# A change to a kernel

A Trainium2 kernel in Tile. Each change is traced through the code before it is run; then its result is given, and at the end why.

## The inputs

The reference program's inputs, by name, type and shape:

~~~text
x: float32 [4, 512, 256]
ctx_1024: float32 [4, 1601, 256]
L0_xattn_gamma_media: float32 [256]
L0_xattn_beta_media: float32 [256]
L0_xattn_gamma_lat: float32 [256]
L0_xattn_beta_lat: float32 [256]
L0_xattn_Wq: float32 [256, 1024]
L0_xattn_bq: float32 [1024]
L0_xattn_Wkv: float32 [256, 2048]
L0_xattn_bkv: float32 [2048]
L0_xattn_Wo: float32 [1024, 256]
L0_xattn_bo: float32 [256]
L0_ffn_w_router: float32 [256, 8]
L0_ffn_w1: float32 [8, 256, 1024]
L0_ffn_w2: float32 [8, 1024, 256]
L0_ffn_bias: float32 [1, 1, 256]
L1_xattn_Wq: float32 [256, 256]
L1_xattn_Wk: float32 [256, 256]
L1_xattn_Wv: float32 [256, 256]
L1_ffn_W1: float32 [8, 256, 1024]
L1_ffn_b1: float32 [8, 1024]
L1_ffn_W2: float32 [8, 1024, 256]
L1_ffn_b2: float32 [8, 256]
L1_ffn_Wr: float32 [256, 8]
L1_ffn_br: float32 [8]
~~~

## The kernel

This version passes the check below. Parts that the changes do not touch are left out, as marked.

~~~python
# ... lines 1 to 4 stand in the diff
from concourse._compat import with_exitstack
from concourse.masks import make_identity
F32 = mybir.dt.float32
I32 = mybir.dt.int32
AF = mybir.ActivationFunctionType
ALU = mybir.AluOpType
AX = mybir.AxisListType
PSUM = bass.MemoryType.PSUM
DRAM = bass.MemoryType.DRAM
P = 128
B, S, D = 4, 512, 256
M = 1601
NT = S // P
NX = B * NT
DC = D // P
# ... lines 20 to 22 left out
L = S + M
NJ = -(-L // P)
NM = -(-M // P)
TAIL = M - (NM - 1) * P
NB = -(-L // P)
# ... lines 28 to 30 left out
HG = P // DH1
E, FF = 8, 1024
FC = FF // P
CAP = 2 * B * S // E
SLOTS = E * CAP
CT = CAP // P
NOWHERE = 65536.0
T = B * S
G = 256
GR = G // P
# ... lines 41 to 47 stand in the diff
WIDE = WB2 + FC
def rows_of(i, n, tail):
    return tail if i == n - 1 else P
# ... lines 51 to 56 stand in the diff
    make_identity(nc, ident)
    flip = [0]
    def evacuate(dst, src):
# ... lines 60 to 64 left out
    def ln_moments(pool, src, n, tail=P, mv=None, some=None):
        if mv is None:
            mv = pool.tile([P, n, 2], F32, tag=f"mv{n}", name="mv")
            if tail < P:
                nc.vector.memset(mv, 1.0)
        for i in some or range(n):
            r = rows_of(i, n, tail)
            st = pool.tile([P, 6], F32, tag="bnst", name="st")
            nc.vector.bn_stats(st[:r], src[:r, i, :])
            nc.vector.bn_aggr(mv[:r, i, :], st[:r])
# ... lines 75 to 85 stand in the diff
        nc.vector.tensor_tensor(t, t, ve, ALU.mult)
        nc.vector.tensor_scalar(t, t, -0.5, 1.5, ALU.mult, ALU.add)
        nc.vector.tensor_tensor(rs, rs, t, ALU.mult)
        return mv, rs
    def ln_apply(dst, src, mv, rs, i, r=P):
        nc.vector.tensor_scalar(
            dst[:r, i, :], src[:r, i, :], mv[:r, i, 0:1], rs[:r, i : i + 1], ALU.subtract, ALU.mult
        )
    def layernorm(pool, dst, src, n):
        mv, rs = ln_stats(pool, src, n)
        for i in range(n):
            ln_apply(dst, src, mv, rs, i)
    def transposed(psum, tag, dst, src, n):
        for c in range(DC):
            tp = psum.tile([P, 4, P], F32, tag=tag, name="tp")
            for i in range(n):
                nc.tensor.transpose(tp[:, i, :], src[:, i, c * P : (c + 1) * P], ident)
            evacuate(dst[:, c, :], tp.rearrange("p i q -> p (i q)")[:, : n * P])
    x = [const.tile([P, NT, D], F32, name=f"x{b}") for b in range(B)]
# ... lines 105 to 107 left out
    slot_x = dram.tile([SLOTS, D], F32, name="slot_x")
    slot_y = dram.tile([SLOTS, D], F32, name="slot_y")
# ... lines 110 to 126 left out
    before = const.tile([P, P], F32, name="before")
# ... lines 128 to 139 left out
    slot = [const.tile([P, NX], I32, name=f"slot{k}") for k in range(2)]
    wr = const.tile([P, DC, E], F32, name="wr")
    bias = const.tile([P, D], F32, name="bias")
    def route(b, rt, psum, tag):
        xn = rt.tile([P, NT, D], F32, tag="xn", name="xn")
# ... lines 145 to 149 left out
        def spread(t):
            return t.unsqueeze(2).to_broadcast([P, NT, E])
# ... lines 152 to 155 left out
        def choose():
# ... lines 157 to 202 left out
            for k in range(2):
                off, at, mine = small("off"), small("at"), wide("mine")
                nc.vector.tensor_tensor(mine, hot[k], ps, ALU.mult)
                nc.vector.tensor_reduce(off, mine, AX.X, ALU.add)
                nc.vector.scalar_tensor_tensor(at, chosen[k], float(CAP), off, ALU.mult, ALU.add)
                nc.vector.tensor_scalar(off, off, float(CAP), NOWHERE, ALU.is_ge, ALU.mult)
                nc.vector.tensor_tensor(at, at, off, ALU.add)
                nc.vector.tensor_copy(slot[k][:, mine_b], at)
        def send():
            for t in range(NT):
                for k in range(2):
                    j = b * NT + t
                    nc.gpsimd.indirect_dma_start(
                        out=slot_x[:, :],
                        out_offset=bass.IndirectOffsetOnAxis(ap=slot[k][:, j : j + 1], axis=0),
                        in_=xn[:, t, :],
                        in_offset=None,
                        bounds_check=SLOTS - 1,
                        oob_is_err=False,
                    )
# ... lines 223 to 245 stand in the diff
                nc.vector.scalar_tensor_tensor(
                    xs, got[2 * t + k], prob[k][:, j : j + 1], xs, ALU.mult, ALU.add
                )
# ... lines 249 to 252 left out
    number_i = const.tile([P, NG], I32, name="number_i")
    nc.gpsimd.iota(number_i, pattern=[[1, NG]], base=0, channel_multiplier=0)
    number = const.tile([P, NG], F32, name="number")
    nc.vector.tensor_copy(number, number_i)
    full = const.tile([P, T // G], F32, name="full")
    nc.vector.tensor_scalar(full, number[:, : T // G], float(G), None, ALU.mult)
# ... lines 259 to 271 left out
    b2 = const.tile([E, D], F32, name="b2")
    def load_second():
        nc.sync.dma_start(wr2, a["Wr"].rearrange("(c p) e -> p c e", p=P))
        nc.sync.dma_start(rbias, a["br"].partition_broadcast(P))
        nc.sync.dma_start(b2, a["b2"])
    def clear_rows(empty):
        nc.gpsimd.memset(empty, 0.0)
        nc.gpsimd.memset(empty[:, :, D : D + 1], NOWHERE)
        for rows in (rows_a, rows_b):
            n = rows.shape[0]
            for i in range(0, n, 4 * P):
                some = rows[i : min(i + 4 * P, n), :]
                nc.sync.dma_start(
                    some.rearrange("(p r) d -> p r d", p=P), empty[:, : some.shape[0] // P, :]
                )
# ... lines 287 to 293 stand in the diff
                xb[:, t, :],
                mv[:, t, 0:1],
                rs[:, t : t + 1],
# ... lines 297 to 299 left out
            nc.vector.tensor_scalar(
                pay[:, t, D : D + 1], lane, float((b * NT + first + t) * P), None, ALU.add
            )
        xnT = two.tile([P, DC, n * P], F32, tag="xnT2", name="xnT2")
        yield
        transposed(psum, tag, xnT, pay, n)
        yield
        ps = psum.tile([P, n, E], F32, tag=tag, name="ps_l2")
# ... lines 308 to 316 left out
        def wide(name):
            return two.tile([P, n, E], F32, tag=name, name=name)
        def small(name):
# ... lines 320 to 326 stand in the diff
        nc.vector.tensor_tensor(lg, ps, rbias.unsqueeze(1).to_broadcast([P, n, E]), ALU.add)
        for t in range(n):
            nc.vector.max(top[:, t, :], lg[:, t, :])
# ... lines 330 to 341 stand in the diff
            cand, hk, ck = wide("cand2"), wide(f"hot2{k}"), small(f"ch2{k}")
            nc.vector.scalar_tensor_tensor(cand, rest, -64.0, iota[:, :n], ALU.mult, ALU.add)
            nc.vector.tensor_reduce(ck, cand, AX.X, ALU.min)
            nc.vector.tensor_tensor(hk, cand, spread(ck), ALU.is_equal)
            nc.vector.tensor_scalar(ck, ck, 64.0, None, ALU.add)
            nc.vector.tensor_tensor(rest, rest, hk, ALU.subtract)
            hot.append(hk)
            chosen.append(ck)
# ... lines 350 to 356 stand in the diff
            nc.vector.tensor_copy(earlier[:, t, :], taken2)
            nc.vector.tensor_tensor(taken2, taken2, cnt[:, t, :], ALU.add)
        ps = psum.tile([P, n, E], F32, tag=tag, name="ps_c2")
        flat = "p t e -> p (t e)"
        nc.tensor.matmul(
            ps.rearrange(flat), lhsT=before, rhs=cnt.rearrange(flat), start=True, stop=False
        )
# ... lines 364 to 370 stand in the diff
            off, place, at, out_of = small("off2"), wide("place"), small("at2"), small("out_of")
            nc.vector.tensor_tensor(place, hot[k], ps, ALU.mult)
            nc.vector.tensor_reduce(off, place, AX.X, ALU.add)
            if b < B - 1:
                for to, width, past in (
                    (place_a, G, ALU.is_ge),
                    (place_b, PLACES, ALU.is_lt),
                ):
                    nc.vector.tensor_scalar(out_of, off, float(G), NOWHERE, past, ALU.mult)
                    nc.vector.tensor_tensor(out_of, out_of, off, ALU.add)
                    nc.vector.scalar_tensor_tensor(
                        at, chosen[k], float(width), out_of, ALU.mult, ALU.add
                    )
                    nc.vector.tensor_copy(to[k][:, mine_b], at)
            else:
                nc.vector.scalar_tensor_tensor(
                    at, chosen[k], float(PLACES), off, ALU.mult, ALU.add
                )
# ... lines 389 to 394 stand in the diff
                    j = b * NT + first + t
                    nc.gpsimd.indirect_dma_start(
                        out=rows[:, :],
                        out_offset=bass.IndirectOffsetOnAxis(ap=at[k][:, j : j + 1], axis=0),
                        in_=pay[:, t, :],
                        in_offset=None,
# ... lines 401 to 425 stand in the diff
        rt = st.enter_context(tc.tile_pool(name="a_rt", bufs=1))
        two = st.enter_context(tc.tile_pool(name="a_two", bufs=2))
        ps_s = st.enter_context(tc.tile_pool(name="a_ps_s", bufs=1, space=PSUM))
        ps_t = st.enter_context(tc.tile_pool(name="a_ps_t", bufs=2, space=PSUM))
        ps_o = st.enter_context(tc.tile_pool(name="a_ps_o", bufs=1, space=PSUM))
# ... lines 431 to 438 left out
        ):
            for k, name in enumerate(names):
                nc.sync.dma_start(dst[:, k, :], a[name])
        nc.sync.dma_start(bo, a["bo"].partition_broadcast(P))
        kvin = one.tile([P, DC, NB, 4, 32], F32, name="kvin")
        nc.vector.memset(kvin[:, :, NB - 2 :, 3, :], 0.0)
        attns = [one.tile([P, LP], F32, name=f"attn{i}") for i in range(2)]
# ... lines 446 to 466 left out
        def keys_input(b, ctx_b):
            state = {}
# ... lines 469 to 472 left out
            def latents():
                state["lat"] = lat = one.tile([P, NT, D], F32, tag="lat", name="lat")
# ... lines 475 to 482 left out
            def group(src, n0, n, col, gb, tail, total):
                for c in range(DC):
                    tp = ps_t.tile([P, 4, P], F32, tag="t", name="tp")
# ... lines 486 to 493 left out
                    at = col
                    while at < col + width:
# ... lines 496 to 499 left out
                        if m <= 32:
                            to = kvin[:, c, c0, k, :m]
                        else:
                            to = kvin[:, c, c0 : c0 + m // 32, k, :]
                            of = of.rearrange("p (c i) -> p c i", i=32)
                        if c:
                            nc.scalar.activation(
# ... lines 507 to 510 left out
                                bias=gb[:, 1, c : c + 1],
# ... lines 512 to 645 left out
        ps = ps_t.tile([P, D], F32, tag="t", name="ps_bo")
# ... lines 647 to 663 left out
        later = [[] for _ in range(n_steps + 4)]
        tiles = {}
# ... lines 666 to 709 left out
                    tiles[n // 2, "of"] = (inv, h, b, t // 2)
# ... lines 711 to 717 left out
                    tiles["ps"] = ps_o.tile([P, 2 * P], F32, tag="o", name="ps_o")
# ... lines 719 to 722 left out
                            tiles["ps"],
                            tiles[p],
                            v_of[part],
                            tiles[p, "of"][1],
# ... lines 727 to 736 left out
                nc.scalar.copy(oT, tiles["ps"])
# ... lines 738 to 740 left out
    gat = ctx.enter_context(tc.tile_pool(name="gat", bufs=2 * NT))
# ... lines 742 to 746 left out
        w2 = wexp.tile([P, FC, D], F32, tag="w2", name="w2")
# ... lines 748 to 753 left out
    def keys_values(psum, tag, b, evacuate=evacuate):
# ... lines 755 to 785 left out
        steps = [lambda j0=j0: some_keys(0, j0) for j0 in range(0, M, 512)]
# ... lines 787 to 793 left out
    def expert(psum, pool, xT, w1, act):
        hT = pool.tile([P, FC, 512], F32, tag="hT", name="hT")
# ... lines 796 to 808 left out
        ps = psum.tile([P, D], F32, tag="y", name="ps_y")
# ... lines 810 to 818 left out
    with ExitStack() as st:
        two = st.enter_context(tc.tile_pool(name="b_two", bufs=2))
        rt = st.enter_context(tc.tile_pool(name="b_rt", bufs=1))
        ps_h = st.enter_context(tc.tile_pool(name="b_ps_h", bufs=3, space=PSUM))
        ps_y = st.enter_context(tc.tile_pool(name="b_ps_y", bufs=2, space=PSUM))
        ps_t = st.enter_context(tc.tile_pool(name="b_ps_t", bufs=2, space=PSUM))
        wexp = st.enter_context(tc.tile_pool(name="b_wexp", bufs=2))
# ... lines 826 to 831 left out
        kvs.append(run(keys_values(ps_h, "h", 1)))
        def gelu_tanh(dst, ps, f):
            nc.scalar.activation(dst, ps, AF.Gelu_apprx_tanh)
        def results(e, hT, w2):
            y = two.tile([P, CT, D], F32, tag="y", name="y")
            for t in range(CT):
                nc.vector.tensor_copy(y[:, t, :], expert_out(ps_y, hT, w2, t))
            nc.sync.dma_start(
                slot_y[e * CAP : (e + 1) * CAP, :].rearrange("(t p) d -> p t d", p=P), y
            )
        last = None
        for e in range(E):
            w1, w2 = w_next
            sx = two.tile([P, CT, D], F32, tag="sx", name="sx")
# ... lines 846 to 848 left out
            sxT = two.tile([P, DC, CAP], F32, tag="xT", name="sxT")
            transposed(ps_t, "t", sxT, sx, CT)
            hT = expert(ps_h, two, sxT, w1, gelu_tanh)
            if last:
                results(*last)
            last = (e, hT, w2)
# ... lines 855 to 861 stand in the diff
        two = st.enter_context(tc.tile_pool(name="c_two", bufs=2))
        six = st.enter_context(tc.tile_pool(name="c_six", bufs=6))
        ps_s = st.enter_context(tc.tile_pool(name="c_ps_s", bufs=3, space=PSUM))
        ps_o = st.enter_context(tc.tile_pool(name="c_ps_o", bufs=1, space=PSUM))
        ps_m = st.enter_context(tc.tile_pool(name="c_ps_m", bufs=1, space=PSUM))
        keyed = [one.tile([P, 2, M], F32, name=f"keyed{o}") for o in range(DC)]
        asked = [one.tile([P, 2, QH], F32, name=f"asked{i}") for i in range(3)]
        shift = [one.tile([P, 2, 2, P], F32, name=f"shift{i}") for i in range(2)]
        for t in shift + asked:
            nc.vector.memset(t, 0.0)
        for t in keyed:
            nc.scalar.activation(
                t, ones[:, 0:1].unsqueeze(1).to_broadcast([P, 2, M]), AF.Copy, scale=in_row[:, 0:1]
# ... lines 875 to 881 stand in the diff
            yield
            for o in range(DC):
                ps = ps_s.tile([P, 512], F32, tag="s", name="ps_q1")
# ... lines 885 to 893 left out
                yield
        units = []
        for b in range(B):
# ... lines 897 to 918 left out
        def maxima(u, g):
            b, o, f = units[u]
            t, k = divmod(g, HG)
            if g == 0:
                tops[u] = two.tile([P, 2, HG, HG], F32, tag="tops", name="tops")
            lo, hi = edges[k], edges[k + 1]
            q0 = f * QH + t * P
            pss = [ps_s.tile([P, 2, 512], F32, tag="s", name=f"ps_s{i}") for i in range(2)]
            for i in range(HG):
                rows = slice(i * DH1, (i + 1) * DH1)
                nc.tensor.matmul(
                    pss[i // 2][:, i % 2, : hi - lo],
                    lhsT=qTs[b][rows, o, q0 : q0 + P],
                    rhs=kvs[b][0][o][rows, lo:hi],
                    start=True,
                    stop=True,
                )
            for pair in range(2):
                nc.vector.tensor_reduce(
                    tops[u][:, t, 2 * pair : 2 * pair + 2, k],
                    pss[pair][:, :, : hi - lo],
                    AX.X,
                    ALU.max,
                )
# ... lines 943 to 952 left out
        def to_row(u):
            ps = ps_m.tile([P, 2, QH], F32, tag="m", name="ps_r")
            for pair in range(2):
                for t in range(2):
                    nc.tensor.transpose(
                        ps[:, pair, t * P : (t + 1) * P], shift[u % 2][:, t, pair, :], ident
                    )
            for r in (32, 96):
                nc.scalar.copy(asked[u % 3][r : r + 1], ps[r : r + 1])
# ... lines 962 to 984 left out
        def add_weights(u, j, pT):
            k = int(j in by_pool)
            if j in (0, by_pool[0]):
                return
            r = rows_of(j, NM, TAIL)
            to = sums[u, k][:r]
            (nc.gpsimd if k else nc.vector).tensor_tensor(to, to, pT[:r], ALU.add)
        def weigh(u, j, pT, ps):
            b, o, f = units[u]
            r = rows_of(j, NM, TAIL)
            for i in range(HG):
                h = o * HG + i
                pair, s = divmod(i, 2)
                nc.tensor.matmul(
# ... lines 999 to 1002 left out
                    stop=j == NM - 1,
                )
        def closing(u, ps):
            b, o, f = units[u]
            oT = two.tile([P, QH], F32, tag="oT", name="oT1")
            nc.scalar.copy(oT, ps)
            yield
            ps = ps_m.tile([P, QH], F32, tag="m", name="ps_n")
            for k in range(2):
                for i in range(HG):
                    pair, s = divmod(i, 2)
                    nc.tensor.matmul(
                        ps[i * DH1 : (i + 1) * DH1, :],
                        lhsT=ones[:, :DH1],
                        rhs=sums[u, k][:, s, pair * QH : (pair + 1) * QH],
# ... lines 1018 to 1024 stand in the diff
            ps = ps_m.tile([P, 2 * P + 2 * HG], F32, tag="m", name="tp_o")
            tp, tot = ps[:, : 2 * P], ps[:, 2 * P :]
            for t in range(2):
                nc.tensor.transpose(tp[:, t * P : (t + 1) * P], oT[:, t * P : (t + 1) * P], ident)
                nc.tensor.matmul(
                    tot[:, t * HG : (t + 1) * HG],
                    lhsT=by[:, t * P : (t + 1) * P],
                    rhs=ident[:, ::DH1],
# ... lines 1033 to 1039 stand in the diff
            nc.vector.tensor_tensor(
                got,
                tp.rearrange("p (h d) -> p h d", d=DH1),
                inv.unsqueeze(2).to_broadcast([P, 2 * HG, DH1]),
                ALU.mult,
            )
            xs = x[b][:, 2 * f : 2 * f + 2, o * P : (o + 1) * P]
            nc.vector.tensor_tensor(
                xs, xs, got.rearrange("p (t h) d -> p t (h d)", t=2), ALU.add
# ... lines 1049 to 1054 stand in the diff
            for k in range(count):
                put(step + k * every, lambda: next(gen, None))
# ... lines 1057 to 1080 stand in the diff
                    kvs.append(kv)
                    yield
                    for f in steps:
# ... lines 1084 to 1089 stand in the diff
            pass
# ... lines 1091 to 1132 stand in the diff
        two = st.enter_context(tc.tile_pool(name="d_two", bufs=2))
        three = st.enter_context(tc.tile_pool(name="d_three", bufs=3))
        four = st.enter_context(tc.tile_pool(name="d_four", bufs=4))
        five = st.enter_context(tc.tile_pool(name="d_five", bufs=5))
        ps_h = st.enter_context(tc.tile_pool(name="d_ps_h", bufs=3, space=PSUM))
        ps_y = st.enter_context(tc.tile_pool(name="d_ps_y", bufs=2, space=PSUM))
        ps_t = st.enter_context(tc.tile_pool(name="d_ps_t", bufs=2, space=PSUM))
        def told(rows, share_of):
            to = five.tile([P, GR], I32, tag="to", name="to")
            share = five.tile([P, GR], F32, tag="share", name="share")
            for r in range(GR):
# ... lines 1144 to 1157 stand in the diff
        def turned(rows, two=two):
            xT = two.tile([P, DC, G], F32, tag="xT2", name="xT2")
            tp = ps_t.tile([P, DC, GR, P], F32, tag="t", name="tp2")
            for c in range(DC):
                for r in range(GR):
                    nc.tensor.transpose(tp[:, c, r, :], rows[r][:, c * P : (c + 1) * P], ident)
            nc.vector.tensor_copy(xT, tp.rearrange("p c r q -> p c (r q)"))
            return xT
        def hidden(w, xT, two=two):
            hT = two.tile([P, FC, G], F32, tag="hT2", name="hT2")
            for f0 in range(0, FC, 2):
                ps = ps_h.tile([P, 2, G], F32, tag="h", name="ps_h2")
                for f in range(2):
                    for c in range(DC):
# ... lines 1172 to 1178 stand in the diff
                        )
                for f in range(2):
                    nc.scalar.activation(
# ... lines 1182 to 1188 stand in the diff
            ps = ps_y.tile([P, D], F32, tag="y", name="ps_y2")
            for f in range(FC):
# ... lines 1191 to 1218 stand in the diff
            ps = ps_t.tile([P, 2, E], F32, tag="t", name="ps_n")
            for k, t in enumerate((taken2, taken_a)):
                nc.tensor.matmul(ps[:, k, :], lhsT=ones, rhs=t, start=True, stop=True)
            ps_x = ps_t.tile([P, NX], F32, tag="t", name="ps_x")
            nc.tensor.matmul(ps_x, lhsT=ones, rhs=over, start=True, stop=True)
            count = one.tile([P, 2, E], F32, name="count")
            nc.vector.tensor_copy(count, ps)
            counts = one.tile([P, 2], F32, name="counts")
            nc.vector.tensor_reduce(counts[:, 1:], ps_x, AX.X, ALU.add)
            yield
            skip = one.tile([P, E], F32, name="skip")
            nc.vector.tensor_scalar(skip, count[:, 1, :], float(G), None, ALU.min)
            rest = one.tile([P, E], F32, name="rest")
            nc.vector.tensor_tensor(rest, count[:, 0, :], skip, ALU.subtract)
            steps = one.tile([P, E, T // G], F32, name="steps")
            nc.vector.tensor_tensor(
                steps, bc(rest, [P, E, T // G], 2), bc(full, [P, E, T // G], 1), ALU.is_gt
            )
            tiles = one.tile([P, E], F32, name="tiles")
            nc.vector.tensor_reduce(tiles, steps, AX.X, ALU.add)
            upto = one.tile([P, E], F32, name="upto")
            sums = one.tile([P, E, E], F32, name="sums")
# ... lines 1241 to 1257 left out
            mine = one.tile([P, NG, E], F32, name="mine2")
            nc.vector.tensor_scalar(mine, past, -1.0, 1.0, ALU.mult, ALU.add)
            nc.vector.tensor_tensor(mine[:, :, 1:], mine[:, :, 1:], past[:, :, : E - 1], ALU.mult)
            yield
            spent = one.tile([P, NG, E], F32, name="spent")
            x_at = one.tile([P, NG], F32, name="x_at")
            nc.vector.tensor_tensor(spent, past, bc(tiles, [P, NG, E], 1), ALU.mult)
            nc.vector.tensor_reduce(x_at, spent, AX.X, ALU.add)
            nc.vector.tensor_tensor(x_at, number, x_at, ALU.subtract)
            held = one.tile([P, NG], F32, name="held")
            nc.vector.tensor_scalar(held, which, float(E), float(G), ALU.is_lt, ALU.mult)
            nc.vector.tensor_tensor(x_at, x_at, held, ALU.mult)
            nc.vector.tensor_tensor(spent, mine, bc(skip, [P, NG, E], 1), ALU.mult)
            nc.vector.tensor_reduce(held, spent, AX.X, ALU.add)
            nc.vector.tensor_tensor(x_at, x_at, held, ALU.add)
            nc.vector.scalar_tensor_tensor(x_at, which, float(PLACES), x_at, ALU.mult, ALU.add)
            nc.vector.tensor_scalar(x_at, x_at, lane[:, 0:1], None, ALU.add)
            x_idx = one.tile([P, GR, NG], I32, name="x_idx")
            nc.vector.tensor_copy(x_idx[:, 0, :], x_at)
            for r in range(1, GR):
                nc.vector.tensor_scalar(x_at, x_at, float(P), None, ALU.add)
                nc.vector.tensor_copy(x_idx[:, r, :], x_at)
            state.update(mine=mine, w_idx=w_idx, x_idx=x_idx, counts=counts_i)
        state = {}
        def further_tile(i):
            rows = []
            for r in range(GR):
                got = three.tile([P, PAY], F32, tag=f"rows{r}", name=f"rows{r}")
                nc.gpsimd.indirect_dma_start(
                    out=got,
                    out_offset=None,
                    in_=rows_b[:, :],
                    in_offset=bass.IndirectOffsetOnAxis(
                        ap=state["x_idx"][:, r, i : i + 1], axis=0
                    ),
                    bounds_check=ROWS + G - 1,
# ... lines 1294 to 1302 stand in the diff
                bounds_check=E * P - 1,
                oob_is_err=False,
            )
            def share_of(to, weights):
# ... lines 1307 to 1320 stand in the diff
        next(rest)
        here = ready(*fetched.pop(0))
# ... lines 1323 to 1348 stand in the diff
                for t0 in range(0, NT, GR):
                    rows, acc = [], spare.tile([P, GR, D], F32, tag="acc", name="acc")
                    nc.vector.memset(acc, 0.0)
                    for r in range(GR):
                        j = b * NT + t0 + r
                        got = spare.tile([P, PAY], F32, tag=f"again{r}", name=f"again{r}")
                        nc.vector.memset(got, 0.0)
                        for of, at in ((rows_a, place_a), (rows_b, place_b)):
                            nc.gpsimd.indirect_dma_start(
                                out=got,
                                out_offset=None,
                                in_=of[:, :],
                                in_offset=bass.IndirectOffsetOnAxis(
                                    ap=at[0][:, j : j + 1], axis=0
                                ),
                                bounds_check=of.shape[0] - 1,
                                oob_is_err=False,
                            )
# ... lines 1367 to 1374 stand in the diff
                            nc.vector.scalar_tensor_tensor(
                                acc[:, r, :],
                                ps,
                                extra[:, b * NT + t0 + r, e : e + 1],
# ... lines 1379 to 1382 left out
                    for r in range(GR):
                        to = spare.tile([P, 1], I32, tag="to", name="to_t")
                        nc.vector.tensor_copy(to, rows[r][:, D : D + 1])
                        add_out(acc[:, r, :], to)
def _laid_out(inputs):
    import numpy as np
    def by_partition(v):
        return np.ascontiguousarray(np.asarray(v).reshape(-1, P).T)
    g = {k: np.asarray(v) for k, v in inputs.items()}
    bkv = g["L0_xattn_bkv"]
    a = {
# ... lines 1394 to 1414 left out
        "wall": np.concatenate(
# ... lines 1416 to 1420 left out
            axis=1,
# ... lines 1422 to 1443 left out
~~~

## The check

Each version is built for the chip and then run in the instruction-level simulator with its race detector on. The run must end, and the outputs must be finite and agree with the reference within bounds. A version can fail by a data race, a semaphore race, a deadlock, NaN or inf, wrong values, a read of memory that it has not written, or a refusal by the build. The simulator fills memory that was never written with NaN and refuses most reads of bytes that still belong to an earlier tile. Tile gives a tile its slot at its first write; tiles of one tag take their slots in the order in which the code first writes them, while other ready work may be reordered; a deadlock over slots is found when the kernel is built.

## Change 1, to the kernel above

~~~diff
--- before.py
+++ after.py
@@ -1,4 +1,4 @@
-from contextlib import ExitStack
+from contextlib import ExitStack, contextmanager
 import concourse.bass as bass
 import concourse.tile as tile
 from concourse import mybir
@@ -41,7 +41,7 @@
 PLACES = T + G
 ROWS = E * PLACES
 NG = (2 * T - 2 * G + E * (G - 1)) // G
-SURE = 12
+SURE = 13
 PAY = D + 1 + E
 WB1 = DC * FF
 WB2 = WB1 + FC * D
@@ -51,6 +51,27 @@
 @with_exitstack
 def xattn_ffn_twice(ctx: ExitStack, tc: tile.TileContext, a: dict, out: bass.AP):
     nc = tc.nc
+    @contextmanager
+    def in_order(*engines):
+        block = nc.cur_bb.bb
+        start = len(block.instructions)
+        yield
+        assert nc.cur_bb.bb is block
+        last = {}
+        for k, ins in enumerate(block.instructions):
+            if ins.engine not in {e.engine for e in engines}:
+                continue
+            if k >= start and ins.engine in last:
+                tc.add_manual_dep(
+                    ins,
+                    last[ins.engine].name,
+                    mybir.DependencyInfo(
+                        mybir.DependencyClass.NoSync, mybir.DependencyReason.DATA
+                    ),
+                    reason="in_order",
+                )
+            last[ins.engine] = ins
+    computing = (nc.tensor, nc.vector, nc.scalar, nc.gpsimd)
     const = ctx.enter_context(tc.tile_pool(name="const", bufs=1))
     dram = ctx.enter_context(tc.tile_pool(name="dram", bufs=1, space=DRAM))
     ident = const.tile([P, P], F32, name="ident")
@@ -75,11 +96,14 @@
         return mv
     def ln_stats(pool, src, n, tail=P):
         return ln_scale(pool, ln_moments(pool, src, n, tail), n)
-    def ln_scale(pool, mv, n):
+    def ln_root(pool, mv, n):
         ve = pool.tile([P, n], F32, tag=f"ve{n}", name="ve")
         nc.vector.tensor_scalar(ve, mv[:, :, 1], EPS, None, ALU.add)
         rs = pool.tile([P, n], F32, tag=f"rs{n}", name="rs")
         nc.scalar.activation(rs, ve, AF.Sqrt)
+        return ve, rs
+    def ln_scale(pool, mv, n, root=None):
+        ve, rs = root or ln_root(pool, mv, n)
         nc.vector.reciprocal(rs, rs)
         t = pool.tile([P, n], F32, tag=f"nt{n}", name="t")
         nc.vector.tensor_tensor(t, rs, rs, ALU.mult)
@@ -223,23 +247,22 @@
         return [normalize, choose, send]
     def collect(b):
         got = []
-        for t in range(NT):
-            for k in range(2):
-                j = b * NT + t
-                g = gat.tile([P, D], F32, tag="g", name="g")
-                nc.vector.memset(g, 0.0)
-                nc.gpsimd.indirect_dma_start(
-                    out=g,
-                    out_offset=None,
-                    in_=slot_y[:, :],
-                    in_offset=bass.IndirectOffsetOnAxis(ap=slot[k][:, j : j + 1], axis=0),
-                    bounds_check=SLOTS - 1,
-                    oob_is_err=False,
-                )
-                got.append(g)
-        return got
-    def add_collected(b, got):
-        for t in range(NT):
+        def one_of(t, k):
+            j = b * NT + t
+            g = gat.tile([P, D], F32, tag="g", name="g")
+            nc.vector.memset(g, 0.0)
+            nc.gpsimd.indirect_dma_start(
+                out=g,
+                out_offset=None,
+                in_=slot_y[:, :],
+                in_offset=bass.IndirectOffsetOnAxis(ap=slot[k][:, j : j + 1], axis=0),
+                bounds_check=SLOTS - 1,
+                oob_is_err=False,
+            )
+            got.append(g)
+        return got, [lambda t=t, k=k: one_of(t, k) for t in range(NT) for k in range(2)]
+    def add_collected(b, got, tiles=range(NT)):
+        for t in tiles:
             for k in range(2):
                 j = b * NT + t
                 xs = x[b][:, t, :]
@@ -287,7 +310,10 @@
     def route2(b, two, psum, tag, first=0, n=NT):
         xb = x[b][:, first : first + n, :]
         pay = two.tile([P, n, PAY], F32, tag="pay", name="pay")
-        mv, rs = ln_stats(two, xb, n)
+        mv = ln_moments(two, xb, n)
+        root = ln_root(two, mv, n)
+        yield
+        mv, rs = ln_scale(two, mv, n, root)
         for t in range(n):
             nc.vector.tensor_scalar(
                 pay[:, t, :D],
@@ -320,7 +346,6 @@
             return two.tile([P, n], F32, tag=name, name=name)
         def spread(t):
             return t.unsqueeze(2).to_broadcast([P, n, E])
-        yield
         lg, wb, keep, rest = wide("lg"), wide("wb"), wide("keep"), wide("rest")
         top = two.tile([P, n, 8], F32, tag="top8", name="top8")
         tot = small("totw")
@@ -330,12 +355,12 @@
         nc.vector.tensor_tensor(keep, lg, top[:, :, 1:2].to_broadcast([P, n, E]), ALU.is_ge)
         nc.vector.tensor_tensor(wb, lg, top[:, :, 0:1].to_broadcast([P, n, E]), ALU.subtract)
         nc.scalar.activation(wb, wb, AF.Exp)
+        yield
         nc.vector.tensor_tensor(wb, wb, keep, ALU.mult)
         nc.vector.tensor_reduce(tot, wb, AX.X, ALU.add)
         nc.vector.reciprocal(tot, tot)
         nc.vector.tensor_tensor(wb, wb, spread(tot), ALU.mult)
         nc.vector.tensor_copy(pay[:, :, D + 1 :], wb)
-        yield
         nc.vector.tensor_copy(rest, keep)
         hot, chosen = [], []
         for k in range(2):
@@ -350,7 +375,6 @@
         mine_b = slice(b * NT + first, b * NT + first + n)
         nc.vector.tensor_reduce(over[:, mine_b], rest, AX.X, ALU.add)
         nc.vector.tensor_tensor(extra[:, mine_b, :], rest, wb, ALU.mult)
-        yield
         cnt, earlier = wide("cnt2"), wide("earlier2")
         nc.vector.tensor_tensor(cnt, hot[0], hot[1], ALU.add)
         for t in range(n):
@@ -364,7 +388,6 @@
         nc.tensor.matmul(
             ps.rearrange(flat), lhsT=ones, rhs=earlier.rearrange(flat), start=False, stop=True
         )
-        yield
         if b == B - 2:
             nc.vector.tensor_copy(taken_a, taken2)
         for k in range(2):
@@ -389,6 +412,24 @@
                 nc.vector.tensor_copy(place_b[k][:, mine_b], at)
                 nc.vector.memset(place_a[k][:, mine_b], int(NOWHERE))
         yield
+        tp = psum.tile([P, 4, P], F32, tag=tag, name="tp_w")
+        for t in range(n):
+            nc.tensor.transpose(tp[:E, t, :], wb[:, t, :], ident)
+        wbT = two.tile([E, n * P], F32, tag="wbT", name="wbT")
+        nc.vector.tensor_copy(wbT, tp[:E, :n].rearrange("p i q -> p (i q)"))
+        for t0 in range(0, n, 2):
+            ps = psum.tile([P, 2, D], F32, tag=tag, name="ps_b2")
+            for k in range(2):
+                t = t0 + k
+                nc.tensor.matmul(
+                    ps[:, k, :], lhsT=wbT[:, t * P : (t + 1) * P], rhs=b2, start=True, stop=True
+                )
+            xs = xb[:, t0 : t0 + 2, :]
+            nc.vector.tensor_tensor(xs, xs, ps, ALU.add)
+            yield
+        nc.sync.dma_start(
+            out[b, first * P : (first + n) * P].rearrange("(t p) d -> p t d", p=P), xb
+        )
         for rows, at in ((rows_a, place_a), (rows_b, place_b))[b == B - 1 :]:
             for k in range(2):
                 for t in range(n):
@@ -401,25 +442,7 @@
                         bounds_check=E * G - 1 if rows is rows_a else ROWS - 1,
                         oob_is_err=False,
                     )
-                yield
-        yield
-        tp = psum.tile([P, 4, P], F32, tag=tag, name="tp_w")
-        for t in range(n):
-            nc.tensor.transpose(tp[:E, t, :], wb[:, t, :], ident)
-        wbT = two.tile([E, n * P], F32, tag="wbT", name="wbT")
-        nc.vector.tensor_copy(wbT, tp[:E, :n].rearrange("p i q -> p (i q)"))
-        for t0 in range(0, n, 2):
-            ps = psum.tile([P, 2, D], F32, tag=tag, name="ps_b2")
-            for k in range(2):
-                t = t0 + k
-                nc.tensor.matmul(
-                    ps[:, k, :], lhsT=wbT[:, t * P : (t + 1) * P], rhs=b2, start=True, stop=True
-                )
-            xs = xb[:, t0 : t0 + 2, :]
-            nc.vector.tensor_tensor(xs, xs, ps, ALU.add)
-        nc.sync.dma_start(
-            out[b, first * P : (first + n) * P].rearrange("(t p) d -> p t d", p=P), xb
-        )
+                    yield
     with ExitStack() as st:
         w = st.enter_context(tc.tile_pool(name="a_w", bufs=1))
         one = st.enter_context(tc.tile_pool(name="a_one", bufs=1))
@@ -855,7 +878,9 @@
             if e + 1 < E:
                 w_next = expert_weights(wexp, "w1", "w2", e + 1)
         results(*last)
-        got0 = collect(0)
+        got0, steps = collect(0)
+        for f in steps:
+            f()
     QH = 2 * P
     with ExitStack() as st:
         one = st.enter_context(tc.tile_pool(name="c_one", bufs=1))
@@ -875,7 +900,12 @@
             )
         def queries(b, qT):
             xn = one.tile([P, NT, D], F32, tag="xn", name="xn")
-            layernorm(two, xn, x[b], NT)
+            mv = ln_moments(two, x[b], NT)
+            root = ln_root(two, mv, NT)
+            yield
+            mv, rs = ln_scale(two, mv, NT, root)
+            for i in range(NT):
+                ln_apply(xn, x[b], mv, rs, i)
             yield
             xnT = one.tile([P, DC, S], F32, tag="xnT", name="xnT")
             transposed(ps_s, "s", xnT, xn, NT)
@@ -1018,7 +1048,6 @@
                         start=k == 0,
                         stop=k == 1,
                     )
-            yield
             by = one.tile([P, QH], F32, tag="by", name="by")
             nc.scalar.copy(by, ps)
             yield
@@ -1033,7 +1062,6 @@
                     start=True,
                     stop=True,
                 )
-            yield
             inv = two.tile([P, 2 * HG], F32, tag="inv", name="inv")
             nc.vector.reciprocal(inv, tot)
             got = one.tile([P, 2 * HG, DH1], F32, tag="got", name="got")
@@ -1049,6 +1077,12 @@
             )
         n_units, per_batch = len(units), 4 * NM
         at = {}
+        first_weights = []
+        def load_first_weights():
+            for i in range(0, WB1, D):
+                g = gat.tile([P, D], F32, tag="g", name="w_g")
+                nc.sync.dma_start(g, a["wall"][:P, i : i + D])
+                first_weights.append(g)
         def put(step, *fs):
             at.setdefault(step, []).extend(fs)
         def spread(step, gen, every=1, count=8):
@@ -1057,24 +1091,28 @@
         def begin(b):
             qTs[b] = two.tile([P, DC, S], F32, tag="qT", name="qT")
         for u in range(1, n_units):
-            for g in range(2 * HG):
-                put(NM * u - 5 - NM + (g * NM) // (2 * HG), lambda u=u, g=g: maxima(u, g))
             put(NM * u - 5, lambda u=u: negated(u))
-            put(NM * u - 3, lambda u=u: to_row(u))
+            put(NM * u - 4, lambda u=u: to_row(u))
             put(NM * u - 12, lambda u=u: load_queries(u))
         for b in range(B):
             s0 = per_batch * b
             if b:
                 put(s0 - 10, lambda b=b: load_keys(b, 0))
                 put(s0, lambda b=b: load_keys(b, 1))
-                spread(s0 + 12, route2(b - 1, one, ps_s, "s"), 3, 13)
+                spread(s0 + 10, route2(b - 1, one, ps_s, "s"), 2, 24)
             if b + 1 < B:
-                got = []
-                put(s0 + 1, lambda b=b, got=got: got.extend(collect(b + 1)), lambda b=b: begin(b + 1))
-                put(s0 + 16, lambda b=b, got=got: add_collected(b + 1, got))
+                put(s0 + 1, lambda b=b: begin(b + 1))
+                got, steps = collect(b + 1)
+                for k, f in enumerate(steps):
+                    put(s0 + 1 + k, f)
+                for t in range(NT):
+                    put(
+                        s0 + 14 + 2 * t,
+                        lambda b=b, got=got, t=t: add_collected(b + 1, got, (t,)),
+                    )
                 def later(b=b):
                     yield from queries(b + 1, qTs[b + 1])
-                spread(s0 + 18, later(), 2, 4)
+                spread(s0 + 22, later(), 2, 5)
             if 1 <= b and b + 1 < B:
                 def projected(b=b):
                     *kv, steps = keys_values(ps_s, "s", b + 1, nc.scalar.copy)
@@ -1084,6 +1122,7 @@
                         f()
                         yield
                 spread(s0 + 2, projected(), 2, 16)
+        put(per_batch * (B - 1) + 4, load_first_weights)
         add_collected(0, got0)
         begin(0)
         for _ in queries(0, qTs[0]):
@@ -1091,42 +1130,44 @@
         load_keys(0, 0)
         load_queries(0)
         load_keys(0, 1)
+        ordered = st.enter_context(in_order(*computing))
         for g in range(2 * HG):
             maxima(0, g)
         negated(0)
         to_row(0)
-        for step in sorted(k for k in at if k < 0):
-            for f in at.pop(step):
-                f()
+        ahead = {}
+        for u in range(1, n_units):
+            for g in range(2 * HG):
+                step = NM * u - 5 - NM + (g * NM) // (2 * HG)
+                ahead.setdefault(max(step, 0) // 2, []).append((u, g))
         held = []
-        to_add = []
-        to_close = None
-        for step in range(0, NM * n_units + 6, 2):
+        for step in range(0, NM * n_units + 10, 2):
+            first, *more = ahead.pop(step // 2, [None])
+            if first:
+                maxima(*first)
             fresh = []
             for k in range(step, step + 2):
                 u, j = divmod(k, NM)
                 if u < n_units:
                     fresh.append((u, j, weights(u, j)))
-            if to_close:
-                if next(to_close, 1):
-                    to_close = None
+            for g in more:
+                maxima(*g)
+            for h in held:
+                add_weights(*h)
             for uw, jw, pT in held:
                 if jw == 0:
                     ps_of = ps_o.tile([P, QH], F32, tag="o", name="ps_o1")
                 weigh(uw, jw, pT, ps_of)
                 if jw == NM - 1:
-                    to_close = closing(uw, ps_of)
-                    next(to_close)
-            for h in to_add:
-                add_weights(*h)
+                    ending = closing(uw, ps_of)
+                    next(ending)
+                    put(step + 4, lambda ending=ending: next(ending))
+                    put(step + 6, lambda ending=ending: next(ending, None))
             for k in range(step, step + 2):
                 for f in at.pop(k, []):
                     f()
-            held = to_add = fresh
-        if to_close:
-            for _ in to_close:
-                pass
-        assert not at, sorted(at)
+            held = fresh
+        assert not at and not ahead, (sorted(at), sorted(ahead))
     kvst.close()
     with ExitStack() as st:
         one = st.enter_context(tc.tile_pool(name="d_one", bufs=1))
@@ -1144,14 +1185,26 @@
                 nc.vector.tensor_copy(to[:, r : r + 1], rows[r][:, D : D + 1])
                 share_of(share[:, r : r + 1], rows[r][:, D + 1 :])
             return rows, to, share
+        def columns(t):
+            return lambda i, n: t[:, i : i + n]
         def first_tile(e):
             rows = []
             for r in range(GR):
                 got = three.tile([P, PAY], F32, tag=f"rows{r}", name=f"rows{r}")
                 nc.sync.dma_start(got, rows_a[e * G + r * P : e * G + (r + 1) * P, :])
                 rows.append(got)
-            w = four.tile([P, WIDE], F32, tag="w", name="w_e")
-            nc.sync.dma_start(w, a["wall"][e * P : (e + 1) * P, :])
+            if e == 0:
+                w2 = one.tile([P, WIDE - WB1], F32, name="w2_first")
+                nc.sync.dma_start(w2, a["wall"][:P, WB1:])
+                w = lambda i, n: (
+                    first_weights[i // D][:, i % D : i % D + n]
+                    if i < WB1
+                    else w2[:, i - WB1 : i - WB1 + n]
+                )
+            else:
+                t = four.tile([P, WIDE], F32, tag="w", name="w_e")
+                nc.sync.dma_start(t, a["wall"][e * P : (e + 1) * P, :])
+                w = columns(t)
             def share_of(to, weights):
                 nc.vector.tensor_copy(to, weights[:, e : e + 1])
             return w, rows, share_of
@@ -1172,7 +1225,7 @@
                         at = c * FF + (f0 + f) * P
                         nc.tensor.matmul(
                             ps[:, f, :],
-                            lhsT=w[:, at : at + P],
+                            lhsT=w(at, P),
                             rhs=xT[:, c, :],
                             start=c == 0,
                             stop=c == DC - 1,
@@ -1182,7 +1235,7 @@
                         hT[:, f0 + f, :],
                         ps[:, f, :],
                         AF.Gelu,
-                        bias=w[:, WB2 + f0 + f : WB2 + f0 + f + 1],
+                        bias=w(WB2 + f0 + f, 1),
                     )
             return hT
         def second(w, hT, r):
@@ -1191,28 +1244,28 @@
                 nc.tensor.matmul(
                     ps,
                     lhsT=hT[:, f, r * P : (r + 1) * P],
-                    rhs=w[:, WB1 + f * D : WB1 + (f + 1) * D],
+                    rhs=w(WB1 + f * D, D),
                     start=f == 0,
                     stop=f == FC - 1,
                 )
             return ps
         flat_out = out.rearrange("b s d -> (b s) d")
-        def add_out(y, to):
+        def add_out(y, to, n=T):
             nc.gpsimd.indirect_dma_start(
-                out=flat_out,
+                out=flat_out[:n, :],
                 out_offset=bass.IndirectOffsetOnAxis(ap=to, axis=0),
                 in_=y,
                 in_offset=None,
-                bounds_check=T - 1,
+                bounds_check=n - 1,
                 oob_is_err=False,
                 compute_op=ALU.add,
             )
-        def results(w, to, share, hT):
+        def results(w, to, share, hT, n=T):
             for r in range(GR):
                 ps = second(w, hT, r)
                 y = five.tile([P, D], F32, tag=f"y{r}", name=f"y{r}")
                 nc.vector.tensor_scalar(y, ps, share[:, r : r + 1], None, ALU.mult)
-                add_out(y, to[:, r : r + 1])
+                add_out(y, to[:, r : r + 1], n)
         def bc(t, shape, at):
             return t.unsqueeze(at).to_broadcast(shape)
         def table():
@@ -1294,9 +1347,9 @@
                     oob_is_err=False,
                 )
                 rows.append(got)
-            w = four.tile([P, WIDE], F32, tag="w", name="w_e")
+            t = four.tile([P, WIDE], F32, tag="w", name="w_e")
             nc.gpsimd.indirect_dma_start(
-                out=w,
+                out=t,
                 out_offset=None,
                 in_=a["wall"],
                 in_offset=bass.IndirectOffsetOnAxis(ap=state["w_idx"][:, i : i + 1], axis=0),
@@ -1307,14 +1360,14 @@
                 of = two.tile([P, E], F32, tag="told", name="told")
                 nc.vector.tensor_tensor(of, weights, state["mine"][:, i, :], ALU.mult)
                 nc.vector.tensor_reduce(to, of, AX.X, ALU.add)
-            return w, rows, share_of
+            return columns(t), rows, share_of
         def routing():
             yield from route2(B - 1, two, ps_t, "t")
             yield from table()
         rest = routing()
         fetched = [first_tile(0), first_tile(1)]
         more = [lambda e=e: first_tile(e) for e in range(2, E)]
-        more += [lambda i=i: further_tile(i) for i in range(SURE)]
+        more += [lambda i=i: further_tile(i) for i in range(SURE + 1)]
         def ready(w, rows, share_of):
             return (w, turned(rows), *told(rows, share_of)[1:])
         last = None
@@ -1323,26 +1376,28 @@
         for i in range(E + SURE):
             w, xT, to, share = here
             hT = hidden(w, xT)
-            for _ in range(3):
+            for _ in range(2):
                 next(rest, None)
             if more:
                 fetched.append(more.pop(0)())
-            if fetched:
+            if i + 1 < E + SURE:
                 here = ready(*fetched.pop(0))
+            next(rest, None)
             if last:
                 results(*last)
-            last = (w, to, share, hT)
+            next(rest, None)
+            last = (w, to, share, hT, T - S if i < E else T)
         results(*last)
         assert next(rest, None) is None
-        n_tiles = tc.nc.values_load(state["counts"][0:1, 0:1], min_val=0, max_val=NG)
-        ties = tc.nc.values_load(state["counts"][0:1, 1:2], min_val=0, max_val=E * T)
-        def beyond(i):
+        n_tiles = nc.values_load(state["counts"][0:1, 0:1], min_val=0, max_val=NG)
+        ties = nc.values_load(state["counts"][0:1, 1:2], min_val=0, max_val=E * T)
+        def beyond(i, fetched=None):
             with tc.If(n_tiles > i):
-                w, xT, to, share = ready(*further_tile(i))
+                w, xT, to, share = ready(*(fetched or further_tile(i)))
                 results(w, to, share, hidden(w, xT))
                 if i + 1 < NG:
                     beyond(i + 1)
-        beyond(SURE)
+        beyond(SURE, fetched.pop())
         spare = st.enter_context(tc.tile_pool(name="d_spare", bufs=1))
         with tc.If(ties > 0):
             for b in range(B):
@@ -1367,8 +1422,9 @@
                         rows.append(got)
                     xT = turned(rows, spare)
                     for e in range(E):
-                        w = spare.tile([P, WIDE], F32, tag="w", name="w_t")
-                        nc.sync.dma_start(w, a["wall"][e * P : (e + 1) * P, :])
+                        t = spare.tile([P, WIDE], F32, tag="w", name="w_t")
+                        nc.sync.dma_start(t, a["wall"][e * P : (e + 1) * P, :])
+                        w = columns(t)
                         hT = hidden(w, xT, spare)
                         for r in range(GR):
                             ps = second(w, hT, r)
~~~

### Trace

1. Hunks in order.
- Import of `contextmanager`; `SURE` 12 to 13.
- `in_order`: NoSync edges between consecutive instructions of each computing engine.
- `ln_scale` split into `ln_root` and `ln_scale`; tags `ve{n}`, `rs{n}`.
- `collect` returns eight step functions; tag `g` of pool `gat` (`bufs=2 * NT` = 8); `add_collected` works per tile.
- `route2`: yields moved; the `tp_w`/`ps_b2` block and the store to `out` move before the scatters; one yield per scatter.
- Phase b runs the steps of `collect(0)` at once.
- `queries` gains a yield; `closing` loses two.
- `load_first_weights`: 8 tiles of tag `g`.
- Schedule: `maxima` goes to `ahead`, `to_row` to `NM*u-4`, new spreads, `add_weights` before `weigh`, `ordered = st.enter_context(in_order(...))`.
- Phase d: `w` becomes a function; `w2_first`; `add_out` over `flat_out[:n]`; `SURE + 1` further tiles; `beyond` takes a tile fetched outside `tc.If`.

2. `in_order`, direction of the edge. The call is `tc.add_manual_dep(ins, last[ins.engine].name, ...)`, the later instruction first and the earlier one by name. The signature reads `(from_inst, to_inst.name, ...)`, and `issue_after(ins)` adds an edge "to `ins` from each instruction the block traces", which queues them behind `ins`. So from is the waiting side, and each engine keeps program order. The body runs when `st` closes; `ordered` is entered last and exits first, and phase c shows no `If`, so `nc.cur_bb.bb is block` holds. The consequence: a slot wait on an instruction placed later in program order on the same engine is now a cycle. Steps 3 to 6 test that per tag.

3. Tag `g`, 8 slots. NM = 13, `per_batch` = 52. `got0` fills all 8 in phase b and `add_collected(0, got0)` reads them before the loop. For b = 0, steps 1..8 write 8 new tiles; adds at 14, 16, 18, 20 read `got[2t]`, `got[2t+1]`, all appended by step 8. For b = 1 the writes at 53..60 follow readers that ended at 20; for b = 2, 105..112 with adds at 118..124. `load_first_weights` runs at step 156 + 4 = 160: WB1 = 2·1024 = 2048, 2048/256 = 8 tiles, all slots free since 124. `gat` is on `ctx` and lives into phase d. The ties branch uses `columns(t)`, and no printed line writes tag `g` afterwards.

4. Tag `m`, one slot. Unit u−1's last j is index k = 13u − 1, produced at S = 2·floor(k/2), weighed at step S+2; the puts give S+6 (`ps_n`, `by`) and S+8 (`tp_o` to the end). Each allocation now has its readers in the same segment: `ps_n` is read by `nc.scalar.copy(by, ps)` before the yield, `tp_o` by `reciprocal(inv, tot)` and the `got` product with no yield between. `to_row` copies `ps_r` at once. No tile of tag `m` is held across another one. The removed yields are what would have held it.

5. Generator counts in `closing`. Two yields remain: `next(ending)` stops after the `oT` copy, the second `next` after `by`, the third with default `None` finishes. Last unit: k = 207, S = 206, weigh at 208, puts at 212 and 214; `range(0, 218, 2)` ends at 216, so `at` empties. The single `ps_o` slot: `oT` copy is emitted straight after the last `weigh`, before the next unit's `ps_of` is written.

6. Tag `s`: `ps_s` has `bufs=3` and tiles of 2 banks; 6 + 1 + 1 = 8 banks, unchanged. `maxima` takes two slots and reduces both in the same call. In `route2`, removing the yields puts `ps_l2` and its read by `lg` in one segment, and `ps_c2` and the `place` products in one segment. `weights` (lines 962 to 984) is left out, so its slot use cannot be counted.

7. `ahead`. For u = 1 the steps are −5 + (13g)//8 = −5, −4, −2, −1, 1, 3, 4, 6: buckets 0,0,0,0,0,1,2,3; `negated(1)` at 8. For u = 2, g = 7: step 19, iteration 18, `negated(2)` at 21 in iteration 20. `tops` has 2 slots: u = 2 starts at step 8, at the head of iteration 8, while `tops[1]` is live and `tops[0]` was read by `negated(0)`. Two live tiles fit. `to_row(u)` at 13u − 4 follows `negated` at 13u − 5 and precedes `weights(u, 0)`. The smallest put is `NM - 12` = 1, so dropping the loop over negative steps loses nothing.

8. When does `maxima(4, 0)` read `qTs[1]`? Step 52 − 18 + 0 = 34. `queries(1)` runs at 22, 24, 26, 28, 30. Yields: root, apply, transposed, then one per `o` (DC = 2). Five nexts cover all of them, as four did before the added yield. It starts at 22, after the last add at 20.

9. `route2(b-1)` in phase c starts at s0 + 10. The last `closing` of batch b−1 has k = s0 − 1, S = s0 − 2, end at s0 + 6, so `x[b-1]` is complete. Yields: root 1, two around `transposed`, one after Exp, one after places, 2 for `ps_b2`, 16 scatters: 23, unless left-out lines add more; 24 nexts. Last at s0 + 56; the next `route2` begins at s0 + 62, so `pay` in pool `one` is released first. For b = 3: 166..212, inside the loop. Both `route2` and `queries` use `ve4`/`rs4`, from different pools.

10. Phase d, `state` before `further_tile(0)`. `more` holds 6 first tiles, so `further_tile(0)` runs at i = 6 after 1 + 4·6 + 2 = 27 nexts. `route2(B-1)` has 7 + 8 = 15 yields; `table` shows two and lines 1241 to 1257 are left out; twelve nexts remain for it. The scatters into `rows_b` are emitted by next 16, before any gather. Trips: 21, `more` 20, readied 1 + 20 of 22 tiles, leaving `further_tile(13)` for `fetched.pop()`. NG = (4096 − 512 + 2040)//256 = 21, so index 13 exists.

11. Slots: tag `w` at trip i holds tiles i−1 to i+2, four of four; `rows` holds i+1, i+2. Tile 0 uses no `w` slot. `w(at, P)`: `at % 256` is 0 or 128, within a 256-column tile. `w(WB1 + f*D, D)` and the bias at 4096..4103 index `w2_first` of 2056 columns, 8224 bytes more per partition; the total cannot be formed.

12. `n = T - S` = 1536 for first tiles. `rows_a` is scattered only for b < B−1, so token numbers are below 1536; empty rows carry `NOWHERE` and drop at `bounds_check=n - 1`. The store of `out[3]` covers rows 1536..2047, disjoint from these adds; further tiles use n = T and overlap it, so Tile orders them. `out[b]` for b < 3 is stored in phase c.

13. The last fetched tile is written outside `tc.If(n_tiles > 13)` and read inside; nested fetches need `w` and `rows` slots, and others are free once `results(*last)` has read them. The Trainium skill's section on conditional blocks does not say how a release crosses an `If`.

14. No printed line gives a fault. The riskiest new access is the forced program order over one-slot tag `m` and three-slot tag `s`; it closes because `reciprocal(inv, tot)` and `nc.scalar.copy(by, ps)` now follow their matmuls with no yield. A slot deadlock in left-out code and the tile crossing the `If` remain the open risks. The version is expected to pass.

Verdict before the run: it passes the check (chance of passing: 62 in 100).

### Result

The version deadlocked.

~~~text
DeadlockException: Deadlock detected!
Tile rows0_17023 (needed by I-17022, BassTileConditionalBlock from kernel.py::1395) is waiting for a slot of tag 'rows0' (without tag= or offset=, a tile's tag is its name) of pool 'd_three' (bufs=3); only 1 of that tag's slots is held (by rows0_16777), but this control-flow block can't start until as many are free as its body uses.
If the tiles on a line above must be live at the same time, raise bufs= for their tag or give some of them another tag.
  line 1496, in kernel: with tile.TileContext(nc) as tc:
~~~

## Trying a fix

The message says that a conditional block cannot start: its body needs slots of tag `rows0` in pool `d_three` (`bufs=3`), and `rows0_16777` holds one. `more` makes `SURE + 1` further tiles, but the trips ready only 21 of 22 fetched tiles, so `further_tile(13)` stays in `fetched`. `beyond(SURE, fetched.pop())` reads it inside an `If` that also nests `further_tile(14)` to `further_tile(20)`. Those seven tiles likely claim all three slots, while the held one is released only after its reading block ends. Tag `w`, four slots, has the same pattern. This repair lets the early tile go before any block that fetches starts. An `If` of its own for it does this at either nesting level; one more buffer could simply be claimed by the body too.

~~~diff
--- before.py
+++ after.py
@@ -1392,11 +1392,14 @@
         n_tiles = nc.values_load(state["counts"][0:1, 0:1], min_val=0, max_val=NG)
         ties = nc.values_load(state["counts"][0:1, 1:2], min_val=0, max_val=E * T)
-        def beyond(i, fetched=None):
+        def beyond(i):
             with tc.If(n_tiles > i):
-                w, xT, to, share = ready(*(fetched or further_tile(i)))
+                w, xT, to, share = ready(*further_tile(i))
                 results(w, to, share, hidden(w, xT))
                 if i + 1 < NG:
                     beyond(i + 1)
-        beyond(SURE, fetched.pop())
+        with tc.If(n_tiles > SURE):
+            w, xT, to, share = ready(*fetched.pop())
+            results(w, to, share, hidden(w, xT))
+        beyond(SURE + 1)
         spare = st.enter_context(tc.tile_pool(name="d_spare", bufs=1))
         with tc.If(ties > 0):
~~~

The first block only reads the early tile and claims no slot of `rows0`, `rows1` or `w`. When it ends, those slots come free, and the chain from 14 to 20 starts with none held, as the old chain from 12 did. No space is added. The new order costs one more sibling `If`. Remaining risks are faults hidden behind the deadlock: the weights gather of a tile past the real count, left-out lines, and the reordered phase c. Chance of passing: 80 in 100.

The patched version passed the check.

The run confirms that reading the early tile in an `If` of its own removes the deadlock; the patched version was not run on a chip. The patch cures the fault and keeps the early fetch. It gives up the nesting: when `n_tiles` is at most 13, a second sibling `If` is still tested. No run tried a fourth `rows0` buffer, or showed that tag `w` alone would fail.

## Why change 1 failed

The deciding rule rests on the message: a block cannot start until the slots of a tag that its body uses are free or already held by tiles that the body itself uses. A tile held across the block's start and not released before it can therefore starve the block. The message gives neither the number that the body uses nor whether the starved block is the outer one or a nested one. That the body uses all three slots, and that the early tile is released only when the block that reads it has ended, is inferred from the code and fits the patch.

In the kernel before the change every fetched tile was readied before `beyond(SURE)`, so no fetched `rows` or `w` tile was held across the `If`.

On a chip. The build stops while the instructions are being ordered, so no program exists and nothing reaches a chip.

The trace in hindsight. Step 13 reached the place and left it without a count: "nested fetches need `w` and `rows` slots, and others are free once `results(*last)` has read them." It took the slots other than the held one to be enough, and did not ask how many the block needs free before it starts. Tile schedules an `If` body as one unit, so the demand of the whole body had to be set against the slots free at entry.

The printed code gave both sides: `bufs=3` less the tile from `fetched.pop()`, against a recursion that goes on while `i + 1 < NG`. Step 10 had already found the leftover tile and NG = 21, but step 11 counted slots only for the main loop.

Step 14's "No printed line gives a fault" was therefore false. The step listed the crossing tile as an open risk and still forecast a pass. It called the program order over tags `m` and `s` the riskiest new access, and the patched version passed with that order unchanged.

To carry over. When a change writes a tile before `tc.If` and reads it inside, check whether the body, nested blocks included, allocates tiles of the same pool and tag. Compare the slots the whole body uses with `bufs` minus the slots held by tiles that the body does not use and that cannot be released before the block starts, and do the same for each nested block.
